# A change to a kernel

A Trainium2 kernel in raw Bass. Each change is traced through the code before it is run; then its result is given, and at the end why.

## The inputs

From the reference program:

~~~python
kernel_name = 'mk_gnn_ffn_d2_gnn_r32_2df3e9'
~~~

The reference program's inputs, by name, type and shape:

~~~text
x: float32 [3125, 256]
src: int32 [53125]
dst: int32 [53125]
edge_weight1: float32 [53125, 1]
L0_gnn_Wq: float32 [256, 256]
L0_gnn_Wk: float32 [256, 256]
L0_gnn_Wv: float32 [256, 256]
L0_gnn_Wp: float32 [256, 256]
L0_gnn_bp: float32 [256]
L0_gnn_ln1_g: float32 [256]
L0_gnn_ln1_b: float32 [256]
L0_gnn_ln2_g: float32 [256]
L0_gnn_ln2_b: float32 [256]
L0_gnn_W1: float32 [256, 1024]
L0_gnn_b1: float32 [1024]
L0_gnn_W2: float32 [1024, 256]
L0_gnn_b2: float32 [256]
L0_ffn_router_w: float32 [8, 256]
L0_ffn_w1: float32 [8, 256, 256]
L0_ffn_b1: float32 [8, 256]
L0_ffn_w2: float32 [8, 256, 256]
L0_ffn_b2: float32 [8, 256]
L1_gnn_W0: float32 [256, 256]
L1_gnn_b0: float32 [256]
L1_gnn_g0: float32 [256]
L1_gnn_beta0: float32 [256]
L1_gnn_W1: float32 [256, 256]
L1_gnn_b1: float32 [256]
L1_gnn_g1: float32 [256]
L1_gnn_beta1: float32 [256]
L1_ffn_Wr: float32 [256, 8]
L1_ffn_br: float32 [8]
L1_ffn_ln_g: float32 [8, 256]
L1_ffn_ln_b: float32 [8, 256]
L1_ffn_W1: float32 [8, 256, 1024]
L1_ffn_b1: float32 [8, 1024]
L1_ffn_W2: float32 [8, 1024, 256]
L1_ffn_b2: float32 [8, 256]
~~~

## The kernel

This version passes the check below. Parts that the changes do not touch are left out, as marked.

~~~python
import math
import numpy as np
import concourse.bass as bass
from concourse import mybir
from contextlib import ExitStack
F32 = mybir.dt.float32
F16 = mybir.dt.float16
F32R = mybir.dt.float32r
I32 = mybir.dt.int32
U16 = mybir.dt.uint16
ALU = mybir.AluOpType
ACT = mybir.ActivationFunctionType
AX = mybir.AxisListType
ALL_MAX = bass.bass_isa.ReduceOp.max
P = 128
N = 3125
D = 256
KD = D // P
NT = -(-N // P)
E = 53125
ET = -(-E // P)
# ... lines 22 to 27 stand in the diff
EPS = 1e-5
NEXP, TOPK = 8, 2
BT = 256
NBLK = (N * TOPK + NEXP * (BT - 1)) // BT
NSLOT = NBLK * BT
# ... lines 33 to 39 stand in the diff
GK = -(-(NT * -(-ET // GT) + 2 * GTURN) // P)
NG = GK * P
VW = D + HEADS
VWC = VW + 1
QW = HEADS * (HD + 1)
KVW = QW + D
# ... lines 46 to 50 left out
HS = 2 * QS
CHUNK = 6
WITHIN = "a window's tiles lie within the edges"
EXACT = 4096
HEAVY = E // EXACT
# ... lines 56 to 110 left out
class Chain:
    def __init__(self, eng, sem):
        self.eng, self.sem, self.n = eng, sem, 0
    def __call__(self, ins):
        ins.then_inc(self.sem, 1)
        self.n += 1
        self.eng.wait_ge(self.sem, self.n)
# ... lines 118 to 167 left out
def at(i, n=1):
    return bass.ds(i, n)
def column(ap, n):
    return ap[:, at(n)]
def finish_ln(k, tag):
    nc, ST = k["nc"], k["ST"]
    with ExitStack() as s:
        tmp = s.enter_context(nc.sbuf_tensor("ln_tmp" + tag, [P, 5, NT + 1], F32))
        msum, diff, m2, sq, std = (tmp[:, j, :] for j in range(5))
        var = k["VAR"][:]
        step = s.enter_context(nc.semaphore("ln_step" + tag))
        var_ready = s.enter_context(nc.semaphore("ln_var_ready" + tag))
        std_ready = s.enter_context(nc.semaphore("ln_std_ready" + tag))
        block = s.enter_context(nc.Block())
        @block.vector
        def _(dve):
            link = Chain(dve, step)
            dve.tensor_tensor(msum, ST[:, :, 1], ST[:, :, 4], ALU.add).then_inc(step, 1)
            dve.tensor_tensor(diff, ST[:, :, 1], ST[:, :, 4], ALU.subtract).then_inc(step, 1)
            link.n = 2
            link(dve.tensor_tensor(m2, ST[:, :, 2], ST[:, :, 5], ALU.add))
            link(dve.tensor_tensor(sq, diff, diff, ALU.mult))
            link(dve.tensor_scalar(m2, m2, 1.0 / D, None, ALU.mult))
            dve.scalar_tensor_tensor(out=var, in0=sq, scalar=0.25, in1=m2, op0=ALU.mult,
                                     op1=ALU.add).then_inc(var_ready, 1)
            dve.wait_ge(std_ready, 1)
            link(dve.reciprocal(k["RSTD"][:], std))
            link(dve.scalar_tensor_tensor(out=k["NMR"][:], in0=msum, scalar=-0.5, in1=k["RSTD"][:],
                                          op0=ALU.mult, op1=ALU.mult))
        @block.scalar
        def _(act):
            act.wait_ge(var_ready, 1)
            act.activation(std, var, ACT.Sqrt, bias=k["EPSC"][:, 0:1]).then_inc(std_ready, 1)
def front(k):
    nc, a, C, ST, X, QX = k["nc"], k["a"], k["C"], k["ST"], k["X"], k["QX"]
    TC = ETP // TCH
    PARTS = ((0, 6), (6, 15), (15, NT))
    HR = 4
    ident, ones = C[:, C_IDENT:C_IDENT + P], C[:, C_ONES:C_ONES + P]
    with ExitStack() as s:
        def sb(name, shape, dt=F32):
            return s.enter_context(nc.sbuf_tensor(name, shape, dt))
        def sem(name):
            return s.enter_context(nc.semaphore(name))
# ... lines 212 to 235 left out
        kv = [sb(f"kv_out{b}", [P, KVW]) for b in range(HR)]
        sq = [sb(f"qk_square{b}", [P, 2 * D]) for b in range(HR)]
# ... lines 238 to 254 left out
        var_ready, std_ready = sem("ln_var_ready0"), sem("ln_std_ready0")
# ... lines 256 to 328 left out
                dve.scalar_tensor_tensor(out=k["VAR"][:, lo:hi], in0=square, scalar=0.25, in1=m2, op0=ALU.mult,
                                         op1=ALU.add).then_inc(var_ready, 1)
# ... lines 331 to 334 left out
                link(dve.scalar_tensor_tensor(out=k["NMR"][:, lo:hi], in0=ln[:, 0, lo:hi], scalar=-0.5,
                                              in1=k["RSTD"][:, lo:hi], op0=ALU.mult, op1=ALU.mult))
            def begin(n):
                wait_if(dve, turned, n + 1 - HR)
                dve.tensor_scalar(hs[n % HR][:], X[:, n, :], k["RSTD"][:, n:n + 1], k["NMR"][:, n:n + 1], ALU.mult,
                                  ALU.add).then_inc(h_ready, 1)
# ... lines 341 to 478 left out
            link(dve.tensor_copy(srcf[:], k["SRC"][:]))
# ... lines 480 to 586 left out
def adjacency(k):
# ... lines 588 to 590 left out
    with ExitStack() as s:
        def sb(name, shape, dt=F32):
            return s.enter_context(nc.sbuf_tensor("adj_" + name, shape, dt))
        def sem(name):
            return s.enter_context(nc.semaphore("adj_" + name))
# ... lines 596 to 635 left out
        def _(dve):
# ... lines 637 to 639 left out
            wide = [P, CHUNK, P]
# ... lines 641 to 668 left out
        def _(pool):
            pool.partition_all_reduce(mostall[:], k["MOST"][:], P, ALL_MAX).then_inc(all_ready, 1)
            pool.memset(k["ACC"][:], 0.0)
            wide = [P, NT + 1, P]
# ... lines 673 to 698 left out
        def _(act):
# ... lines 700 to 702 left out
            def last_onehot(w, b):
                p = b % 2
                f, m, v0 = chunks_of(act, ENG.Activation, w)
                with act.Fori(0, m) as j:
# ... lines 707 to 709 left out
                    act.activation(far[p][:], countf[:], ACT.Square, scale=-1.0,
                                   bias=column(smod, t)).then_inc(far_ready[p], 1)
# ... lines 712 to 719 left out
            act.activation(bound[:, 0:2], mostall[:, 0:2], ACT.Sqrt).then_inc(root_ready, 1)
# ... lines 721 to 730 left out
    return eng.tensor_scalar(out, rows, column(k["RSTD"], n), column(k["NMR"], n), ALU.mult, ALU.add)
def heads(ap):
    return ap.rearrange("p (h c) -> p h c", c=HD + 1)
def group_of(nc, engine, table, u):
    packed, = table_values(nc, engine, table, u, [GPACK * (NT + 1) - 1])
    why = "the chip computed the table within these bounds"
    return (nc.s_assert_within(packed & (GPACK - 1), 0, ET, skip_runtime_bounds_check_because=why),
            nc.s_assert_within(packed >> (GPACK.bit_length() - 1), 0, NT, skip_runtime_bounds_check_because=why))
def attention_edges(k):
    nc, a, C, QX, ACC = k["nc"], k["a"], k["C"], k["QX"], k["ACC"]
    ident, where = C[:, C_IDENT:C_IDENT + P], k["WHERE"]
    ENG = mybir.EngineType
    RING = GTURN
    SOON = RING - 1
    with ExitStack() as s:
        def sb(name, shape, dt=F32):
# ... lines 747 to 754 stand in the diff
        oht = [sb(f"onehot_turned{q}", [P, GT, P]) for q in range(2)]
        prod = sb("qk_prod", [P, GT, QW])
        red = [sb(f"qk_sum{q}", [P, GT, HEADS]) for q in range(2)]
        wv = [spare[:, GT * (P * RING + VWC * v):GT * (P * RING + VWC * (v + 1))].rearrange("p (j c) -> p j c", c=VWC)
              for v in range(4)]
        pQ = [s.enter_context(nc.psum_tensor(f"p_edge_q{q}", [P, GT, 4 * P], F32)) for q in range(2)]
        pT = [s.enter_context(nc.psum_tensor(f"p_turned{q}", [P, 4, P], F32)) for q in range(2)]
        pA = [s.enter_context(nc.psum_tensor(f"p_sums{q}", [P, 4 * P], F32)) for q in range(2)]
        kv_in, idx_ready = [k[f"kv_in{r}"] for r in range(RING)], sem("idx_ready")
        tally = sem("tally")
# ... lines 765 to 775 left out
                    step(RING * i + r, r, i, False)
            return turns
# ... lines 778 to 783 stand in the diff
                    pool.indirect_dma_start(kv[r][:, j, :], None, a["kv"], bass.IndirectOffsetOnAxis(
                        ap=idx[r][:, j:j + 1], axis=0)).then_inc(kv_in[r], 16)
            over_pairs_of_tiles(pool, step)
        @block.vector
        def _(dve):
            def weigh(u, r):
                dve.wait_ge(exp_ready, u + 1)
                dve.tensor_tensor(wv[r % 4][:, :, 0:D].rearrange("p j (h c) -> p j h c", c=HD),
                                  kv[r][:, :, QW:KVW].rearrange("p j (h c) -> p j h c", c=HD),
                                  wv[r % 4][:, :, D:VW].unsqueeze(3).to_broadcast([P, GT, HEADS, HD]),
# ... lines 794 to 800 stand in the diff
                dve.wait_ge(acc_done, before)
                dve.tensor_tensor(ACC[:, at(w), :], ACC[:, at(w), :], pA[q][:, 0:VWC].unsqueeze(1),
                                  ALU.add).then_inc(acc_done, 1)
            def step(u, r, i, first):
                q = r % 2
                dve.wait_ge(kv_in[r], 16 * GT * (i + 1))
                dve.wait_ge(q_ready, u + 1)
                wait_if(dve, red_ready, u)
                dve.tensor_tensor(prod[:], kv[r][:, :, 0:QW], pQ[q][:, :, 0:QW], ALU.mult).then_inc(prod_ready, 1)
# ... lines 810 to 817 left out
                if not (first and r < 3):
                    accumulate(u - 3, 1 - q, u, u + 1)
# ... lines 820 to 826 stand in the diff
            accumulate(RING * n - 3, 1, RING * n, RING * n + 1)
            accumulate(RING * n - 2, 0, RING * n + 1, RING * n + 2)
            accumulate(RING * n - 1, 1, RING * n + 2, RING * n + 3)
        @block.scalar
        def _(act):
            def onehots(u, r, q):
                t, w = group_of(nc, ENG.Activation, k["GROUPS"], u)
                wait_if(act, oh_ready, u - 1)
                for j in range(GT):
                    ins = act.activation(dist[q][:, j, :], where[:, at(w), :].squeeze(1), ACT.Square, scale=-1.0,
                                         bias=column(k["DST"], t + j))
# ... lines 838 to 842 left out
            def copy_turned(u, q):
                act.wait_ge(turned, u + 1)
                wait_if(act, q_ready, u - 1)
                act.copy(oht[q][:], pT[q][:, 0:GT, :]).then_inc(oht_ready, 1)
            def step(u, r, i, first):
# ... lines 848 to 852 left out
                for j in range(GT):
                    ins = act.activation(wv[r % 4][:, j, D:VW], red[q][:, j, :], ACT.Exp, scale=1.0 / math.sqrt(HD),
                                         bias=column(k["BIAS"], t + j))
# ... lines 856 to 866 left out
        def _(pe):
# ... lines 868 to 893 left out
            pe.sem_inc(sums_ready, 2)
# ... lines 895 to 902 left out
def attention_max(k):
# ... lines 904 to 906 left out
    with ExitStack() as s:
        def sb(name, shape, dt=F32):
            return s.enter_context(nc.sbuf_tensor("amax_" + name, shape, dt))
        def sem(name):
            return s.enter_context(nc.semaphore("amax_" + name))
# ... lines 912 to 923 stand in the diff
        block = s.enter_context(nc.Block())
        def over_edge_tiles(eng, step_of):
            groups = eng.value_load(k["MAXRUNS"][0:1, 0:1], min_val=1, max_val=NG)
            tiles = eng.value_load(k["MAXRUNS"][0:1, 1:2], min_val=1, max_val=GT)
# ... lines 928 to 931 left out
        def _(pool):
            def tile(v, g, j):
                t, _ = group_of(nc, mybir.EngineType.Pool, k["GROUPS"], g)
                pool.wait_ge(tile_done, v + 1)
                pool.sem_inc(tally, 1)
                pool.tensor_copy(idx[:], k["SRC"][:, at(t + j)]).then_inc(idx_ready, 1)
                pool.wait_ge(idx_ready, v + 1)
                pool.sem_inc(tally, 1)
# ... lines 940 to 945 stand in the diff
            def tile(v, g, j):
                def then(ins, n):
                    ins.then_inc(step, 1)
                    dve.wait_ge(step, STEPS * v + n)
                t, w = group_of(nc, mybir.EngineType.DVE, k["GROUPS"], g)
                then(dve.tensor_scalar(oh[:], iota, column(C, C_WBASE + w), column(k["DST"], t + j), ALU.add,
                                       ALU.is_equal), 1)
                dve.sem_inc(oh_ready, 1)
# ... lines 954 to 956 left out
                dve.wait_ge(kv_in, 16 * v + 16)
                dve.wait_ge(q_ready, v + 1)
                then(dve.tensor_tensor(prod[:], kv[:, 0:QW], pQ[:, 0:QW], ALU.mult), 3)
                then(dve.tensor_reduce(score[:], heads(prod[:]), AX.X, ALU.add), 4)
# ... lines 961 to 967 stand in the diff
                then(dve.tensor_reduce(best[:, 4:8], pC[1][:], AX.X, ALU.max), 6)
                then(dve.tensor_tensor(most[:, at(w), :], most[:, at(w), :], best[:].unsqueeze(1), ALU.max), 7)
                dve.sem_inc(tile_done, 1)
            dve.sem_inc(tile_done, 1)
            dve.memset(most[:], -FAR).then_inc(step, 1)
            dve.wait_ge(step, 1)
            dve.sem_inc(step, -1)
# ... lines 975 to 979 left out
        def _(pe):
            def tile(v, g, j):
# ... lines 982 to 985 left out
                pe.matmul(pQ[:, 0:QW], oht[:], QX[:, at(w), :].squeeze(1), start=True, stop=True).then_inc(q_ready, 1)
# ... lines 987 to 991 left out
def attention_out(k):
    nc, a, C, X, ACC, R, ST = k["nc"], k["a"], k["C"], k["X"], k["ACC"], k["R"], k["ST"]
    ident = C[:, C_IDENT:C_IDENT + P]
    with ExitStack() as s:
        def sb(name, shape, dt=F32):
            return s.enter_context(nc.sbuf_tensor(name, shape, dt))
        def sem(name):
            return s.enter_context(nc.semaphore(name))
# ... lines 1000 to 1029 left out
                dve.scalar_tensor_tensor(out=part[b][:].unsqueeze(1), in0=X[:, at(n), :], scalar=column(k["RSTD"], n),
                                         in1=pO[b][:, 0:D].unsqueeze(1), op0=ALU.mult,
                                         op1=ALU.add).then_inc(part_ready, 1)
# ... lines 1033 to 1035 left out
                dve.scalar_tensor_tensor(out=R[:, at(n), :], in0=part[b][:].unsqueeze(1), scalar=column(k["NMR"], n),
                                         in1=bp[:].unsqueeze(1), op0=ALU.add, op1=ALU.add).then_inc(r_ready, 1)
# ... lines 1038 to 1074 left out
def ffn_blocks(k, ln2):
    nc, a, C, X, R, ST = k["nc"], k["a"], k["C"], k["X"], k["R"], k["ST"]
    ident = C[:, C_IDENT:C_IDENT + P]
    hidden = FFN
    HC, BR = hidden // P, BT // P
# ... lines 1080 to 1087 left out
    with ExitStack() as s:
        def sb(what, shape, dt=F32):
            return s.enter_context(nc.sbuf_tensor("ffn" + what, shape, dt))
        def sem(what):
            return s.enter_context(nc.semaphore("ffn" + what))
# ... lines 1093 to 1100 left out
        pY = [[s.enter_context(nc.psum_tensor(f"ffn_p_y{b}{r}", [P, 4 * P], F32)) for r in range(BR)]
# ... lines 1102 to 1107 left out
        small_step, spread, var_ready, std_ready = sem("_small_step"), sem("_spread"), sem("_var"), sem("_std")
        ln2_in, ln2_added = sem("_ln2_in"), sem("_ln2_added")
        early_normed, early_scaled, early_x = sem("_early_normed"), sem("_early_scaled"), sem("_early_x")
        heavy = Heavy(k, s, pY[1][0], pY[1][1])
# ... lines 1112 to 1165 left out
                dve.scalar_tensor_tensor(out=k["VAR"][:, 0:EARLY], in0=sq, scalar=0.25, in1=m2, op0=ALU.mult,
                                         op1=ALU.add).then_inc(var_ready, 1)
# ... lines 1168 to 1171 left out
                link(dve.scalar_tensor_tensor(out=k["NMR"][:, 0:EARLY], in0=small[:, 0, :], scalar=-0.5, in1=rstd,
                                              op0=ALU.mult, op1=ALU.mult))
# ... lines 1174 to 1267 left out
class Logits:
    def __init__(self, k, stack, layer, chunks_, tiles):
        nc = k["nc"]
        self.k, self.layer, self.chunks, self.tiles = k, layer, chunks_, tiles
        tag = f"logits{layer}_"
        def sem(name):
            return stack.enter_context(nc.semaphore(tag + name))
# ... lines 1275 to 1282 left out
    def tensor(self, pe, x_ready):
        X, C = self.k["X"], self.k["C"]
# ... lines 1285 to 1319 left out
class Heavy:
# ... lines 1321 to 1323 left out
        def sb(name, shape, dt=F32):
            return stack.enter_context(nc.sbuf_tensor("heavy_" + name, shape, dt))
# ... lines 1326 to 1332 left out
    def vector(self, dve):
        k, C = self.k, self.k["C"]
        link = Chain(dve, self.step)
        wide = [P, HEAVY, NT]
# ... lines 1337 to 1362 left out
    def sync(self, sp):
# ... lines 1364 to 1374 left out
        sp.wait_ge(self.written, 32 * HEAVY)
    def tensor(self, pe):
        C = self.k["C"]
# ... lines 1378 to 1382 left out
        pe.matmul(self.pS[:, NT:NT + HEAVY], ones, self.mine[:], start=True, stop=True).then_inc(self.summed, 1)
def heavy_row(nc, eng, k, h):
    return eng.value_load(k["HEAVY_ROWS"][0:1, h:h + 1], min_val=0, max_val=NT * P - 1)
# ... lines 1386 to 1390 left out
def ffn(k):
    nc, X, R, ST = k["nc"], k["X"], k["R"], k["ST"]
    finish_ln(k, "1")
    with ExitStack() as s:
        ln2 = s.enter_context(nc.sbuf_tensor("ln2_rows", [P, 2, D], F32))
        ffn_blocks(k, ln2)
        finish_ln(k, "2")
        early = 12
        normed = s.enter_context(nc.semaphore("normed"))
# ... lines 1400 to 1405 stand in the diff
            logits.sync(sp)
        @block.tensor
# ... lines 1408 to 1410 left out
        def _(act):
            for c, part in chunks_:
                for n in range(part.start, part.stop):
                    ins = act.activation(R[:, n, :], R[:, n, :], ACT.Identity, bias=k["NMR"][:, n:n + 1],
                                         scale=k["RSTD"][:, n:n + 1])
                ins.then_inc(normed, 1)
# ... lines 1417 to 1422 stand in the diff
            link = Chain(dve, step_done)
            for c, part in chunks_:
                dve.wait_ge(normed, c + 1)
                link(dve.tensor_tensor(R[:, part, :], R[:, part, :],
                                       ln2[:, 0:1, :].to_broadcast([P, part.stop - part.start, D]), ALU.mult))
# ... lines 1428 to 1435 stand in the diff
    byexp, bytok = [P, NT, NEXP], [P, NEXP, NT]
    tag = f"route{layer}_"
    with ExitStack() as s:
        def sb(name, shape, dt=F32):
            return s.enter_context(nc.sbuf_tensor(tag + name, shape, dt))
        def sem(name):
            return s.enter_context(nc.semaphore(tag + name))
        rbias = sb("b", [P, NT * NEXP])
        lg, prob, cand, hit1, hit2 = (sb(n, byexp) for n in ("logits", "prob", "cand", "hit1", "hit2"))
        top = sb("top", [P, NT])
        m1, m2, rank, wsum = (sb(n, [P, NT]) for n in ("first", "second", "rank", "wsum"))
        member, cum, slot = sb("member", bytok), k["RUN"], sb("slot", byexp)
        before = sb("before", bytok)
# ... lines 1449 to 1463 left out
        def _(dve):
            def wide(v):
# ... lines 1466 to 1539 left out
def second_ln(k):
    nc = k["nc"]
    with ExitStack() as s:
        std = s.enter_context(nc.sbuf_tensor("std2", [P, NT + 1], F32))
        std_ready, step = s.enter_context(nc.semaphore("std2_ready")), s.enter_context(nc.semaphore("ln2_step"))
# ... lines 1545 to 1559 left out
        def sb(name, shape, dt=F32):
            return stack.enter_context(nc.sbuf_tensor(tag + name, shape, dt))
# ... lines 1562 to 1567 left out
        self.first, self.by = sb("first_tile", [1, NB]), sb("needed_by", [1, NGRP, NB])
# ... lines 1569 to 1574 left out
        link = Chain(dve, self.step)
# ... lines 1576 to 1580 left out
        link(dve.scalar_tensor_tensor(out=self.cut[:, 1, :], in0=self.cut[:, 0, :], scalar=-float(BT), in1=ends,
                                      op0=ALU.add, op1=ALU.min))
# ... lines 1583 to 1590 left out
        link(dve.scalar_tensor_tensor(out=self.tiles[:], in0=self.expert[:, 0:1].to_broadcast([P, 2]), scalar=-float(NT),
                                      in1=self.count[:], op0=ALU.mult, op1=ALU.add))
        link(dve.tensor_scalar(self.tiles[:], self.tiles[:], 0.0, float(NT - 1), ALU.max, ALU.min))
        link(dve.scalar_tensor_tensor(out=self.key[:], in0=self.tiles[:, 0:1], scalar=float(TILES), in1=self.tiles[:, 1:2],
                                      op0=ALU.mult, op1=ALU.add))
        link(dve.tensor_scalar(self.key[:], self.key[:], float(P), pid, ALU.mult, ALU.add))
        link(dve.scalar_tensor_tensor(out=self.key[:], in0=self.past[:], scalar=float(TILES * TILES * P), in1=self.key[:],
                                      op0=ALU.mult, op1=ALU.add))
        dve.tensor_scalar(self.diag[:], ident, self.key[:, 0:1], None, ALU.mult).then_inc(self.diag_ready, 1)
        link(dve.scalar_tensor_tensor(out=self.tiles[:, 1:2], in0=self.past[:], scalar=float(P), in1=self.tiles[:, 1:2],
                                      op0=ALU.mult, op1=ALU.add))
# ... lines 1602 to 1605 left out
        link(dve.scalar_tensor_tensor(out=self.word[:], in0=self.expert[:], scalar=64.0, in1=pid, op0=ALU.mult,
                                      op1=ALU.add))
# ... lines 1608 to 1638 left out
    X, own = k["X"], slice(GN * g, GN * g + GN)
# ... lines 1640 to 1652 left out
def experts(k, layer):
    nc, a, C, X, ST = k["nc"], k["a"], k["C"], k["X"], k["ST"]
    ident = C[:, C_IDENT:C_IDENT + P]
    hidden, affine, name, tag = (D, FFN)[layer], layer == 1, f"experts{layer}", f"experts{layer}_"
    HC, BR = hidden // P, BT // P
# ... lines 1658 to 1662 left out
    RING = 8
    with ExitStack() as s:
        def sb(what, shape, dt=F32):
            return s.enter_context(nc.sbuf_tensor(tag + what, shape, dt))
        def sem(what):
            return s.enter_context(nc.semaphore(tag + what))
        pack = k["PACK"] = [sb(f"pack{b}", [P, SIZE]) for b in range(2)]
        pack_in = k["PACK_IN"] = [sem(f"pack_in{b}") for b in range(2)]
        normed = sb("normed", [P, NT, D]) if layer else k["R"][:, 0:NT, :]
# ... lines 1672 to 1679 left out
        sums, warm = [sb(f"sum{b}", [P, D]) for b in range(RING)], sb("warm", [P, 1])
        pT = s.enter_context(nc.psum_tensor(tag + "p_turned", [P, KD, BT], F32))
        pH = [s.enter_context(nc.psum_tensor(f"{tag}p_hidden{c}", [P, 4 * P], F32)) for c in range(NH)]
        pY = [[s.enter_context(nc.psum_tensor(f"{tag}p_y{b}{r}", [P, 4 * P], F32)) for r in range(BR)]
# ... lines 1684 to 1690 left out
        back_in = [k[f"y_in{own_or_first(n)}"] for n in range(NT)]
        scattered = [k[f"scattered{layer}_{g}"] for g in range(NGRP)]
# ... lines 1693 to 1698 stand in the diff
        block = s.enter_context(nc.Block())
        slots_in = a["slots_in"].rearrange("(j r p) d -> j p r d", p=P, r=BR)
# ... lines 1701 to 1706 left out
        def _(sp):
            def load_rows(j, b, used):
# ... lines 1709 to 1711 left out
                sp.sem_inc(tally, 1)
                sp.wait_ge(landed, group)
                sp.sem_inc(tally, 1)
                sp.dma_start(rows[b][:], slots_in[at(slot)].squeeze(0)).then_inc(rows_in[b], 16)
                return e
            def load_rest(e, b):
                sp.dma_start(rest[b][:], a[name][at(e), :, G:SIZE].squeeze(0)).then_inc(rest_in[b], 16)
            def store(j, b, ready):
                slot, _ = block_of(nc, mybir.EngineType.SP, k, j)
                sp.wait_ge(y_ready, ready)
                sp.sem_inc(tally, 1)
                sp.dma_start(slots_out[at(slot)].squeeze(0), y[b][:]).then_inc(y_out[b], 16)
            def light_step(j, b, i, first, last):
                load_rows(j + 1, 1 - b, j)
                _, e = block_of(nc, mybir.EngineType.SP, k, j)
                if not first:
                    sp.wait_ge(y_ready, j - 1)
                    sp.sem_inc(tally, 1)
# ... lines 1730 to 1791 left out
        def _(dve):
# ... lines 1793 to 1803 left out
            def step(j, b, i, first, last):
# ... lines 1805 to 1808 left out
                wait_if(dve, y_out[b], 16 * i if not first else 0)
# ... lines 1810 to 1817 left out
            def add_second(n):
                dve.wait_ge(first_done, n - GN * POOLED0 + 1)
                dve.scalar_tensor_tensor(out=X[:, n, :], in0=back[:, n, 1, :], scalar=k["W12"][:, n, 1:2],
                                         in1=sums[n % RING][:], op0=ALU.mult, op1=ALU.add).then_inc(x_ready, 1)
            def spread_of(n):
                if n < GN * POOLED0:
# ... lines 1824 to 1833 stand in the diff
                normalised(n)
            order.vector(dve)
# ... lines 1836 to 1843 left out
            for n in range(GN * POOLED0):
                spread_of(n)
            sums_of = (add_first, add_second, spread_of)
            for n in range(GN * POOLED0, NT + len(sums_of) - 1):
# ... lines 1848 to 1853 stand in the diff
                _, e = block_of(nc, mybir.EngineType.Activation, k, j)
                act.copy(pack[b][:, 0:G], every[:, at(e), :].squeeze(1)).then_inc(copied, 1)
            def step(j, b, i, first, last):
                if layer:
                    if not first:
# ... lines 1859 to 1862 left out
                for h in range(HC):
                    act.wait_ge(hidden_done, HC * j + h + 1)
                    act.activation(hid[b][:, h, :], pH[h % NH][:, 0:BT], ACT.Gelu,
                                   bias=pack[b][:, B1 + h:B1 + h + 1]).then_inc(gelu_done, 1)
                if not layer and not (isinstance(j, int) and j == 0):
                    store(j - 1, 1 - b, j)
            def store(j, b, ready):
                slot, _ = block_of(nc, mybir.EngineType.Activation, k, j)
                act.wait_ge(y_ready, ready)
                act.dma_start(slots_out[at(slot)].squeeze(0), y[b][:]).then_inc(y_out[b], 16)
# ... lines 1873 to 1884 left out
                add_residual(2 * GN, 4 * GN)
            n = over_blocks(act, step)
# ... lines 1887 to 1892 stand in the diff
                pe.wait_ge(rows_in[b], 16 * (half[0] + 1))
                wait_if(pe, tT_ready, j)
# ... lines 1895 to 1926 left out
def moe(k, layer):
    nc = k["nc"]
    with ExitStack() as s:
        for name, shape, dt in (("W12", [P, NT, TOPK], F32), ("SLOT", [P, NT, TOPK], I32),
                                ("CSLOT", [P, NT, TOPK], I32), ("EPAIRS", [1, 1], I32), ("RUN", [P, NEXP, NT], F32),
                                ("ENDS", [P, NEXP + 1], F32), ("ADJ", [P, NEXP], F32), ("BINC", [P, NEXP], F32),
                                ("ORDER", [1, NB], I32), ("NEED", [1, NGRP], I32), ("WHEN", [1, NB], I32),
                                ("RSTD2", [P, NT + 1], F32), ("NMR2", [P, NT + 1], F32)):
            k[name] = s.enter_context(nc.sbuf_tensor(f"{name}_{layer}", shape, dt))
        moe_route(k, layer)
# ... lines 1937 to 1944 stand in the diff
    pid, index = C[:, C_WCOL:C_WCOL + 1], C[:, C_COUNT:C_COUNT + NO]
    EARLY = HS // P
    COUNT, FIRST = (EARLY, NT - EARLY), (0, EARLY)
# ... lines 1948 to 1956 left out
    RING, SUMS = 4, 8
    HC, BR = FFN // P, BT // P
# ... lines 1959 to 1964 left out
    with ExitStack() as s:
        def sb(name, shape, dt=F32):
            return s.enter_context(nc.sbuf_tensor("ge_" + name, shape, dt))
        def sem(name):
            return s.enter_context(nc.semaphore("ge_" + name))
# ... lines 1970 to 1976 left out
        ring = sb("y", [P, RING, D])
# ... lines 1978 to 1981 left out
        gap, warm = sb("gap", [P, NT]), sb("warm", [P, 1])
        with ExitStack() as graph:
# ... lines 1984 to 1986 left out
            wide = [own(f"counts_wide{b}", [P, HS], F32R) for b in range(2)]
# ... lines 1988 to 2000 left out
        normed = zT[:].rearrange("p c t -> p (c t)").rearrange("p (n d) -> p n d", d=D)
# ... lines 2002 to 2012 left out
        lg, cand, hit1, hit2, slot = ([v[:, 0:COUNT[ph], :] for ph in range(2)] for v in
                                      (carve(EARLY, NEXP) for _ in range(5)))
        top1, top2, rank = ([v[:, 0:COUNT[ph]] for ph in range(2)] for v in (carve(EARLY) for _ in range(3)))
        member, cum, before = ([carve(NEXP, COUNT[ph]) for ph in range(2)] for _ in range(3))
# ... lines 2017 to 2025 left out
        limit, end, begin, last, first, key, past, full, early, pos, shift, word, unit = (carve(1) for _ in range(13))
# ... lines 2027 to 2043 left out
        deg_done, r_ready, step, spread = sem("deg_done"), sem("r_ready"), sem("step"), sem("spread")
        cleared, biased, totals_ready = sem("sums_cleared"), sem("bias_added"), sem("totals_ready")
        spares_ready = sem("spares_ready")
        var_ready, std_ready, normal = sems("var", 4), sems("std", 4), sems("normal", 4)
# ... lines 2048 to 2058 left out
        landed, tally, pack_in, rows_in = sem("landed"), sem("tally"), sems("pack_in", 2), sems("rows_in", 2)
# ... lines 2060 to 2157 left out
        def _(act):
# ... lines 2159 to 2181 left out
            def deviation(q):
                h = q % 2
                act.wait_ge(var_ready[q], 1)
                act.activation(small[h][:, 4, :], k["VAR"][:, SPAN[h][0]:SPAN[h][1]], ACT.Sqrt,
                               bias=k["EPSC"][:, 0:1]).then_inc(std_ready[q], 1)
# ... lines 2187 to 2206 left out
            def input_deviations(ph):
                lo, hi = SPAN[ph]
                act.wait_ge(x_var, ph + 1)
                act.activation(small[ph][:, 4, :], k["VAR"][:, lo:hi], ACT.Sqrt,
                               bias=k["EPSC"][:, 0:1]).then_inc(x_std, 1)
                act.wait_ge(x_square, ph + 1)
                act.activation(small[ph][:, 3, :], k["RSTD2"][:, lo:hi], ACT.Sqrt,
                               bias=k["EPSC"][:, 0:1]).then_inc(x_std2, 1)
# ... lines 2215 to 2245 left out
            def step_of(j, b, i):
                if not (isinstance(j, int) and j < 2):
                    act.wait_ge(e_done, j - 1)
                for h in range(HC):
                    act.wait_ge(hidden_done, HC * j + h + 1)
                    act.activation(hid[b][:, h, :], pH[h % NH][:, 0:BT], ACT.Gelu,
                                   bias=pack[b][:, B1 + h:B1 + h + 1]).then_inc(gelu_done, 1)
# ... lines 2253 to 2272 left out
        def _(pool):
# ... lines 2274 to 2276 left out
            for i in range(2 * NT):
                layer, n = i // NT, i % NT
                pool.wait_ge(high_ready, i + 1)
                pool.tensor_tensor(ylo[:, n, :], y[i % RING], yhi[:, n, :].bitcast(F32), ALU.subtract).then_inc(low_ready, 1)
                pool.tensor_tensor(R[:, n, :], y[i % RING], brows[layer][:, 0, :], ALU.add).then_inc(biased, 1)
            for ph in range(2):
                pool.wait_ge(slots_ready, 2 * ph + 1)
                units = [u for u in range(UNITS) if SPAN[ph][0] <= UNIT_LO[u] < SPAN[ph][1]]
                for u in units:
                    for n in range(UNIT_LO[u], UNIT_LO[u + 1]):
                        pool.wait_ge(normed_ready, n + 1)
                        for j in range(TOPK):
                            pool.indirect_dma_start(a["slots_in"], bass.IndirectOffsetOnAxis(
                                ap=k["SLOT"][:, n, j:j + 1], axis=0), normed[:, n, :], None).then_inc(scattered[u], 16)
                    if u > units[0]:
                        pool.wait_ge(scattered[u - 1], 16 * TOPK * (UNIT_LO[u] - UNIT_LO[u - 1]))
                        pool.sem_inc(landed, 1)
                pool.wait_ge(scattered[units[-1]], 16 * TOPK * (UNIT_LO[units[-1] + 1] - UNIT_LO[units[-1]]))
                pool.sem_inc(landed, 1)
            pool.wait_ge(order_ready, 2)
            pool.wait_ge(slots_ready, 4)
            for g in range(NGRP):
                turns = pool.value_load(k["NEED"][0:1, g:g + 1], min_val=1, max_val=NO // 2 - 1)
                pool.wait_ge(y_out[0], 16 * (turns + 1))
                pool.sem_inc(tally, 1)
                pool.wait_ge(y_out[1], 16 * turns)
                pool.sem_inc(tally, 1)
                for n in range(GN * g, min(GN * g + GN, NT)):
                    for j in range(TOPK):
                        pool.indirect_dma_start(back[j][:, n, :], None, a["slots_out"], bass.IndirectOffsetOnAxis(
                            ap=k["CSLOT"][:, n, j:j + 1], axis=0)).then_inc(back_in[n], 16)
                if g < POOLED1:
                    pool_sums(pool, k, g, back, back_in, 2, weighed, pooled, weights_ready, 1)
# ... lines 2310 to 2316 stand in the diff
                                  ALU.add).then_inc(z_ready, 1)
            def round_y(i):
# ... lines 2319 to 2341 left out
            def take(q, lo, hi):
                for j in TAKE[q][lo:hi]:
                    n = FIRST[q % 2] + j
                    bank, off, _ = place_of(q % 2, j)
                    dve.scalar_tensor_tensor(out=R[:, n, :], in0=bank[:, off:off + D], scalar=k["INVDEG"][:, n:n + 1],
                                             in1=R[:, n, :], op0=ALU.mult, op1=ALU.add).then_inc(r_ready, 1)
# ... lines 2348 to 2352 left out
            def variance(h, ready):
                lo, hi = SPAN[h]
                st = ST[:, lo:hi, :]
                msum, diff, m2, sq = (small[h][:, j, :] for j in range(4))
# ... lines 2357 to 2361 left out
                dve.scalar_tensor_tensor(out=k["VAR"][:, lo:hi], in0=sq, scalar=0.25, in1=m2, op0=ALU.mult,
                                         op1=ALU.add).then_inc(ready, 1)
# ... lines 2364 to 2369 left out
                link(dve.scalar_tensor_tensor(out=k["NMR"][:, SPAN[h][0]:SPAN[h][1]], in0=small[h][:, 0, :], scalar=-0.5,
                                              in1=rstd, op0=ALU.mult, op1=ALU.mult))
# ... lines 2372 to 2377 left out
                    dve.tensor_scalar(R[:, n, :], R[:, n, :], k["RSTD"][:, n:n + 1], k["NMR"][:, n:n + 1], ALU.mult,
                                      ALU.add).then_inc(normal[q], 1)
# ... lines 2380 to 2403 left out
            def second_factors(ph):
                lo, hi = SPAN[ph]
                std = small[ph][:, 3, :]
# ... lines 2407 to 2410 left out
            def choose(ph):
# ... lines 2412 to 2416 left out
                bias = rbias[:, NEXP * lo:NEXP * hi].rearrange("p (t e) -> p t e", e=NEXP)
# ... lines 2418 to 2420 left out
                                       by_tile(k["NMR"][:, lo:hi]), ALU.mult))
# ... lines 2422 to 2633 left out
            for m in range(NT - 3):
                round_y(m + 2)
# ... lines 2636 to 2641 stand in the diff
            widen_totals(0)
            round_y(NT - 1)
# ... lines 2644 to 2959 left out
def spread(row):
# ... lines 2961 to 2969 left out
def layout(inputs):
# ... lines 2971 to 2976 left out
    return {
# ... lines 2978 to 2986 left out
        "rbias1": spread(np.tile(i["L1_ffn_br"], NT)),
# ... lines 2988 to 2994 left out
def program(nc, a):
    with ExitStack() as life:
        k = {"nc": nc, "a": a}
        def keep(name, shape, dt=F32, until=life):
            k[name] = until.enter_context(nc.sbuf_tensor(name + "_kept", shape, dt))
# ... lines 3000 to 3009 left out
        with ExitStack() as gnn:
# ... lines 3011 to 3014 left out
            with ExitStack() as att:
# ... lines 3016 to 3027 left out
                keep("COUNTF", [P, QS], F32, att)
                keep("NOUGHT", [P, P], F16, att)
                keep("SMOD", [P, ETP + CHUNK], F32, att)
                keep("KEY", [P, ETP + CHUNK], F32, att)
                front(k)
# ... lines 3033 to 3040 stand in the diff
            moe(k, 0)
            recycle_semaphores(nc)
# ... lines 3043 to 3056 left out
~~~

## The check

Each version is built for the chip and then run in the instruction-level simulator with its race detector on. The run must end, and the outputs must be finite and agree with the reference within bounds. A version can fail by a data race, a semaphore race, a deadlock, NaN or inf, wrong values, a read of memory that it has not written, or a refusal by the build. The simulator fills memory that was never written with NaN and refuses most reads of bytes that still belong to an earlier tile. The race detector takes semaphore waits and drains, with what follows from them, as order. Queue order serves between TensorE's matmuls and transposes, except in the row-tile case below; on another engine it does not order a compute instruction's write after an earlier compute instruction's read, whatever the distance. It also counts as data races, when nothing orders them, two engines on one PSUM bank and 32-partition quadrant, reads included; two matmuls from different row tiles of one tiling mode into one bank and quadrant; and two Pool instructions in which different Q7 cores both read or both write the same 16 partitions, the cores being counted from each operand's start partition. A wait on an engine's compute instruction covers its earlier compute instructions. Most reads of SBUF or PSUM bytes last written under another tensor's name are refused, padding included.

## Change 1, to the kernel above

~~~diff
--- before.py
+++ after.py
@@ -22,6 +22,7 @@
 ETP = ET + 4
 GT = 2
 GTURN = 8
+SOONER = 4
 GPACK = 512
 HEADS, HD = 8, 32
 FFN = 1024
@@ -33,7 +34,7 @@
 NB = NBLK + 2
 GN = 4
 NGRP = -(-NT // GN)
-POOLED0, POOLED1 = 4, 5
+POOLED0, POOLED1 = 3, 5
 TILES = 32
 TOGETHER = 4 * GN
 PAD_DST = NT * P
@@ -747,8 +748,7 @@
             return s.enter_context(nc.sbuf_tensor(name, shape, dt))
         def sem(name):
             return s.enter_context(nc.semaphore(name))
-        kv = [sb(f"kv_pair{r}", [P, GT, KVW]) for r in range(RING)]
-        idx = [sb(f"gather_idx{r}", [P, GT], I32) for r in range(RING)]
+        kv, idx = [k["KVRING"][:, r] for r in range(RING)], [k["IDXRING"][:, r] for r in range(RING)]
         spare = k["R"][:].rearrange("p n d -> p (n d)")
         oh = [spare[:, GT * P * r:GT * P * (r + 1)].rearrange("p (j q) -> p j q", q=P) for r in range(RING)]
         dist = [sb(f"dst_distance{q}", [P, GT, P]) for q in range(2)]
@@ -778,6 +778,8 @@
         @block.gpsimd
         def _(pool):
             def step(u, r, i, first):
+                if first and r < SOONER:
+                    return
                 pool.wait_ge(idx_ready, u + 1)
                 pool.sem_inc(tally, 1)
                 for j in range(GT):
@@ -794,7 +796,7 @@
                                   ALU.mult).then_inc(wv_ready, 1)
             def fetch(u, r):
                 t, _ = group_of(nc, ENG.DVE, k["GROUPS"], u)
-                dve.tensor_copy(idx[r][:], k["SRC"][:, at(t, GT)]).then_inc(idx_ready, 1)
+                dve.tensor_copy(idx[r], k["SRC"][:, at(t, GT)]).then_inc(idx_ready, 1)
             def accumulate(u, q, sums, before):
                 _, w = group_of(nc, ENG.DVE, k["GROUPS"], u)
                 dve.wait_ge(sums_ready, sums)
@@ -820,7 +822,8 @@
             for v in range(4):
                 dve.memset(wv[v][:, :, VW:VWC], 1.0)
             dve.sem_inc(acc_done, 4)
-            for u in range(SOON):
+            dve.sem_inc(idx_ready, SOONER)
+            for u in range(SOONER, SOON):
                 fetch(u, u)
             n = over_pairs_of_tiles(dve, step)
             weigh(RING * n - 1, RING - 1)
@@ -912,12 +915,13 @@
         idx, kv = sb("idx", [P, 1], I32), sb("kv", [P, KVW])
         oh, oht, pen = sb("onehot", [P, P]), sb("onehot_turned", [P, P]), sb("penalty", [P, P])
         prod, score = sb("prod", [P, QW]), sb("score", [P, HEADS])
-        cand, best = sb("candidates", [P, HEADS, P]), sb("best", [P, HEADS])
+        cand, best = k["R"][:, 0:HEADS * P // D, :].rearrange("p n d -> p (n d)").rearrange("p (h q) -> p h q", q=P), sb(
+            "best", [P, HEADS])
         most = sb("most", [P, NT + 1, HEADS])
         pT = s.enter_context(nc.psum_tensor("amax_p_turned", [P, 4 * P], F32))
         pQ = s.enter_context(nc.psum_tensor("amax_p_q", [P, 4 * P], F32))
         pC = [s.enter_context(nc.psum_tensor(f"amax_p_cand{b}", [P, 4, P], F32)) for b in range(2)]
-        idx_ready, tally, kv_in = sem("idx_ready"), sem("tally"), k["amax_kv_in"]
+        idx_ready, tally, kv_in, ring_ready = sem("idx_ready"), sem("tally"), k["amax_kv_in"], sem("ring_ready")
         oh_ready, turned, oht_ready, q_ready = sem("oh_ready"), sem("turned"), sem("oht_ready"), sem("q_ready")
         cand_ready, cand_turned, tile_done, step = (sem("cand_ready"), sem("cand_turned"), sem("tile_done"),
                                                     sem("step"))
@@ -940,6 +944,15 @@
                 pool.indirect_dma_start(kv[:], None, a["kv"], bass.IndirectOffsetOnAxis(
                     ap=idx[:, 0:1], axis=0)).then_inc(kv_in, 16)
             over_edge_tiles(pool, tile)
+            for u in range(SOONER):
+                t, _ = group_of(nc, mybir.EngineType.Pool, k["GROUPS"], u)
+                pool.tensor_copy(k["IDXRING"][:, u], k["SRC"][:, at(t, GT)]).then_inc(ring_ready, 1)
+            for u in range(SOONER):
+                pool.wait_ge(ring_ready, u + 1)
+                pool.sem_inc(tally, 1)
+                for j in range(GT):
+                    pool.indirect_dma_start(k["KVRING"][:, u, j, :], None, a["kv"], bass.IndirectOffsetOnAxis(
+                        ap=k["IDXRING"][:, u, j:j + 1], axis=0)).then_inc(k[f"kv_in{u}"], 16)
         @block.vector
         def _(dve):
             STEPS = 7
@@ -961,7 +974,7 @@
                 then(dve.tensor_scalar(score[:], score[:], 1.0 / math.sqrt(HD), column(k["BIAS"], t + j), ALU.mult,
                                        ALU.add), 5)
                 wide = [P, HEADS, P]
-                dve.tensor_tensor(cand[:], pen[:].unsqueeze(1).to_broadcast(wide),
+                dve.tensor_tensor(cand, pen[:].unsqueeze(1).to_broadcast(wide),
                                   score[:].unsqueeze(2).to_broadcast(wide), ALU.add).then_inc(cand_ready, 1)
                 dve.wait_ge(cand_turned, v + 1)
                 dve.tensor_reduce(best[:, 0:4], pC[0][:], AX.X, ALU.max)
@@ -1400,6 +1413,9 @@
         step_done, x_ready = s.enter_context(nc.semaphore("ffn_step")), s.enter_context(nc.semaphore("ffn_x_ready"))
         chunks_ = [(c, slice(lo, hi)) for c, (lo, hi) in enumerate(((early, 17), (17, 21), (21, NT)))]
         logits = Logits(k, s, 0, chunks_, list(range(NT)))
+        moments = s.enter_context(nc.sbuf_tensor("ffn_ln_moments", [P, 5, NT + 1], F32))
+        var_ready, std_ready = s.enter_context(nc.semaphore("ffn_ln_var")), s.enter_context(nc.semaphore("ffn_ln_std"))
+        spread = s.enter_context(nc.semaphore("ffn_ln_spread"))
         block = s.enter_context(nc.Block())
         @block.sync
         def _(sp):
@@ -1417,6 +1433,8 @@
                 logits.scalar(act, slice(4 * c, 4 * c + 4))
             for _, part in chunks_:
                 logits.scalar(act, part)
+            act.wait_ge(var_ready, 1)
+            act.activation(moments[:, 4, :], k["VAR"][:], ACT.Sqrt, bias=k["EPSC"][:, 0:1]).then_inc(std_ready, 1)
             logits.finish(act)
         @block.vector
         def _(dve):
@@ -1428,8 +1446,21 @@
                 dve.tensor_tensor(X[:, part, :], X[:, part, :], R[:, part, :], ALU.add).then_inc(x_ready, 1)
                 dve.wait_ge(x_ready, c + 1)
                 for n in range(part.start, part.stop):
-                    dve.bn_stats(ST[:, n, :], X[:, n, :])
-    finish_ln(k, "3")
+                    dve.bn_stats(ST[:, n, :], X[:, n, :]).then_inc(spread, 1)
+            dve.wait_ge(spread, NT - early)
+            msum, diff, m2, sq, std = (moments[:, j, :] for j in range(5))
+            link(dve.tensor_tensor(msum, ST[:, :, 1], ST[:, :, 4], ALU.add))
+            link(dve.tensor_tensor(diff, ST[:, :, 1], ST[:, :, 4], ALU.subtract))
+            link(dve.tensor_tensor(m2, ST[:, :, 2], ST[:, :, 5], ALU.add))
+            link(dve.tensor_tensor(sq, diff, diff, ALU.mult))
+            link(dve.tensor_scalar(m2, m2, 1.0 / D, None, ALU.mult))
+            dve.wait_ge(normed, len(chunks_))
+            dve.scalar_tensor_tensor(out=k["VAR"][:], in0=sq, scalar=0.25, in1=m2, op0=ALU.mult,
+                                     op1=ALU.add).then_inc(var_ready, 1)
+            dve.wait_ge(std_ready, 1)
+            link(dve.reciprocal(k["RSTD"][:], std))
+            link(dve.scalar_tensor_tensor(out=k["NMR"][:], in0=msum, scalar=-0.5, in1=k["RSTD"][:], op0=ALU.mult,
+                                          op1=ALU.mult))
 def moe_route(k, layer):
     nc, a, C = k["nc"], k["a"], k["C"]
     tri, ones = (C[:, c:c + P] for c in (C_TRI, C_ONES))
@@ -1693,6 +1724,8 @@
         tally, residual, gain_ready = sem("tally"), sem("residual"), sem("gain_ready")
         gain = sb("gain", [P, NT])
         weighed, pooled = sem("weighed"), sem("pooled")
+        moments = sb("ln_moments", [P, 5, NT + 1])
+        ln_step, var_ready, std_ready, spread = sem("ln_step"), sem("ln_var"), sem("ln_std"), sem("ln_spread")
         order = Order(k, s, tag, pY[1][0], pY[1][1])
         normed_ready, landed = sem("normed_ready"), sem("landed")
         rstd, nmr = (k["RSTD2"], k["NMR2"]) if layer else (k["RSTD"], k["NMR"])
@@ -1824,10 +1857,25 @@
                     dve.wait_ge(pooled, TOPK * (n // GN + 1))
                 else:
                     dve.wait_ge(x_ready, n - GN * POOLED0 + 1)
-                dve.bn_stats(ST[:, n, :], X[:, n, :])
+                dve.bn_stats(ST[:, n, :], X[:, n, :]).then_inc(spread, 1)
             def normalised(n):
                 dve.tensor_scalar(normed[:, n, :], X[:, n, :], rstd[:, n:n + 1], nmr[:, n:n + 1], ALU.mult,
                                   ALU.add).then_inc(normed_ready, 1)
+            def finish_moments():
+                link = Chain(dve, ln_step)
+                dve.wait_ge(spread, NT)
+                msum, diff, m2, sq, std = (moments[:, j, :] for j in range(5))
+                link(dve.tensor_tensor(msum, ST[:, :, 1], ST[:, :, 4], ALU.add))
+                link(dve.tensor_tensor(diff, ST[:, :, 1], ST[:, :, 4], ALU.subtract))
+                link(dve.tensor_tensor(m2, ST[:, :, 2], ST[:, :, 5], ALU.add))
+                link(dve.tensor_tensor(sq, diff, diff, ALU.mult))
+                link(dve.tensor_scalar(m2, m2, 1.0 / D, None, ALU.mult))
+                dve.scalar_tensor_tensor(out=k["VAR"][:], in0=sq, scalar=0.25, in1=m2, op0=ALU.mult,
+                                         op1=ALU.add).then_inc(var_ready, 1)
+                dve.wait_ge(std_ready, 1)
+                link(dve.reciprocal(k["RSTD"][:], std))
+                link(dve.scalar_tensor_tensor(out=k["NMR"][:], in0=msum, scalar=-0.5, in1=k["RSTD"][:], op0=ALU.mult,
+                                              op1=ALU.mult))
             if not layer:
                 dve.tensor_scalar(gain[:], rstd[:, 0:NT], 1.0, None, ALU.add).then_inc(gain_ready, 1)
             for n in range(2 * GN):
@@ -1848,6 +1896,8 @@
                 for late, part in reversed(list(enumerate(sums_of))):
                     if GN * POOLED0 <= n - late < NT:
                         part(n - late)
+            if not layer:
+                finish_moments()
         @block.scalar
         def _(act):
             def copy_weights(j, b):
@@ -1887,6 +1937,9 @@
             if not layer:
                 store(2 * n, 0, 2 * n + 1)
                 add_residual(4 * GN, NT)
+                act.activation(warm[:], k["EPSC"][:], ACT.Sqrt)
+                act.wait_ge(var_ready, 1)
+                act.activation(moments[:, 4, :], k["VAR"][:], ACT.Sqrt, bias=k["EPSC"][:, 0:1]).then_inc(std_ready, 1)
         @block.tensor
         def _(pe):
             def turn(j, b):
@@ -1937,8 +1990,6 @@
         if layer:
             second_ln(k)
         experts(k, layer)
-        if layer == 0:
-            finish_ln(k, "4")
 def graph_and_experts(k):
     nc, a, C, X, R, ST = k["nc"], k["a"], k["C"], k["X"], k["R"], k["ST"]
     ident, ones, tri = (C[:, c:c + P] for c in (C_IDENT, C_ONES, C_TRI))
@@ -2310,7 +2361,7 @@
         @block.vector
         def _(dve):
             link = Chain(dve, step)
-            heavy = [heavy_row(nc, dve, k, h) for h in range(HEAVY)]
+            heavy = []
             def make_z(n):
                 wait_if(dve, turned, n - 1)
                 dve.tensor_scalar(z[n % 2], X[:, n, :], k["RSTD"][:, n:n + 1], k["NMR"][:, n:n + 1], ALU.mult,
@@ -2636,6 +2687,8 @@
                 if m + 4 < NT:
                     make_z(m + 4)
                 add_up(m + 1)
+                if m < HEAVY:
+                    heavy.append(heavy_row(nc, dve, k, m))
             fill_spares(0)
             add_up(NT - 2)
             add_up(NT - 1)
@@ -3033,8 +3086,11 @@
                 keep("ACC", [P, NT + 1, VWC], F32, att)
                 keep("WHERE", [P, NT + 1, P], F32, att)
                 adjacency(k)
-                attention_max(k)
-                attention_edges(k)
+                with ExitStack() as ring:
+                    keep("KVRING", [P, GTURN, GT, KVW], F32, ring)
+                    keep("IDXRING", [P, GTURN, GT], I32, ring)
+                    attention_max(k)
+                    attention_edges(k)
                 attention_out(k)
             recycle_semaphores(nc)
             ffn(k)
~~~

### Trace

1. The hunks, in order.
- Constants: SOONER = 4 is new, and POOLED0 goes from 4 to 3.
- attention_edges: kv and idx become views of KVRING and IDXRING. Pool skips r < 4 of the first trip. DVE adds 4 to idx_ready and fetches u = 4..6 only.
- attention_max: cand moves into R, ring_ready is new, and Pool appends four index copies and eight gathers on kv_in0..3.
- ffn: finish_ln "3" moves into the block, with moments, var_ready, std_ready and spread.
- experts: the same for finish_ln "4" (layer 0), with ln_step.
- moe drops its call. graph_and_experts spreads the heavy row loads over a loop. program allocates the rings.

2. First gathers. NT is 25, KVW = 8*33+256 = 520. For u = 0, Pool copies two columns of SRC into IDXRING[:, 0] and increments ring_ready to 1. It then runs `pool.wait_ge(ring_ready, u + 1)` and issues two gathers of [P, 520] rows. Each adds 16 to kv_in0, making 32. For u = 3 the wait is 4 and kv_in3 reaches 32. A gather reads indices only after the copy completed. The index operand `k["IDXRING"][:, u, j:j + 1]` is [P, 1] int32, and the destination row of 520 floats is contiguous. Indirect DMA from Pool is legal.

3. Does attention_edges count them once? DVE waits `16 * GT * (i + 1)` = 32 on kv_in[0] at u = 0, met only by both early gathers, since Pool returns for r < 4 when first. At i = 1 the wait is 64, which needs the two gathers of u = 8 as well. For r = 4..7 nothing early is added, and 32 comes from the ordinary step. The full count covers both DMAs, so no partial count is used.

4. idx_ready. DVE adds 4, then fetches 4, 5, 6 for 5, 6, 7. Pool's first real wait is u = 4, value 5, met by sem_inc plus the copy for slot 4. Copies finish in order on DVE. The fetch that fills slot 7 is made in the loop, giving 8, as before. For u = 8 the value 9 needs the fetch into slot 0. The loop's fetch line is left out, but SOON is still 7, so its target is unchanged. Slot 0's index bytes were read by the early gather, whose completion DVE took with kv_in[0] >= 32. That closes the write after read across the two blocks.

5. Can the early gathers collide with anything? They are issued before attention_edges begins. Slots 0..3 of KVRING are touched next by DVE after kv_in. DVE's first fetches write IDXRING slots 4..6, which are other bytes. Both tensors live in the `ring` stack around both calls, so no other tensor receives those bytes. a["kv"] is already gathered from by the preceding loop in the same Pool stream.

6. Space for the ring. It takes 8*2*520*4 = 33280 bytes plus 64, and is now present in attention_max too. attention_max's own tensors come to roughly 6 KiB after cand leaves. attention_edges keeps dist, oht and prod of about 6 KiB beside the same ring. The peak barely moves.

7. cand in R: `HEADS * P // D` = 4, so R[:, 0:4, :] gives 1024 floats, seen as [P, 8, 128]. DVE writes all of it before cand_ready. The reader on PE is left out. The next write follows `dve.wait_ge(cand_turned, v + 1)` of the previous tile. No printed line in that block uses R otherwise, and attention_edges takes R as spare only in its own block. The name written and read is the same R.

8. ffn counts. Chunks are 12..16, 17..20 and 21..24, 13 tiles in all, each adding one to spread. `dve.wait_ge(spread, NT - early)` is 13, the whole sum. Columns 0..11 of ST must come from ffn_blocks, whose lines are left out. The removed finish_ln read the same columns, including column 25. Each of the five moment operations is followed by a Chain wait, so sq and m2 are complete before VAR is formed.

9. Is RSTD overwritten while ACT still scales R with it? `dve.wait_ge(normed, len(chunks_))` is 3, after the last Identity of the last chunk. Further, std_ready comes from an ACT instruction behind those. DVE takes reciprocal only after it. ACT waits var_ready after its logits parts, and those depend on x_ready, which DVE gives before the moments. No cycle is found. Logits.finish is left out.

10. experts, with POOLED0 = 3. The first loop takes spread_of for 0..11, waiting pooled 2, 4, 6. The second runs n = 12..26. Its stages handle 12..24, and x_ready waits go from 1 to 13, with first_done likewise `n - 12 + 1`. The pieces sum to 12+13 = 25, the value of `dve.wait_ge(spread, NT)`. Tiles 12..15 now go from Pool to DVE.

11. Could those four tiles have a shared gather semaphore? back_in uses own_or_first(n), whose body is left out, as is add_first. TOGETHER stays 16, equal to the old GN*POOLED0 and no longer to the new 12. If that constant sets which tiles share, a per-tile wait at 12..15 could be met by other gathers. The printed lines do not show this, so it remains an uncertainty and not a finding. ACT's add_residual(2*GN, 4*GN) still covers tile 12..15, and the last call covers 16..24.

12. finish_moments hazards. DVE's earlier reads of RSTD in normalised and gain precede the bn_stats waited on through spread. ACT's residual reads, if any, precede its Sqrt, and DVE writes RSTD after std_ready. The moments are therefore behind both. ACT needs var_ready only after all its residual work, so DVE's tile sums never wait on that Sqrt. warm is [P, 1] and unread in the printed lines, and EPSC's declaration is left out. Each activation is SBUF to SBUF. The local name spread hides the module function only where no printed line calls it.

13. Heavy rows. HEAVY = 53125 // 4096 = 12, and the loop has NT - 3 = 22 trips, so all 12 are appended at m = 0..11. A use before trip m would index an empty list at build time. Printed uses before that point do not exist, and the functions that use heavy are left out. The values come from HEAVY_ROWS, and none of the printed lines here write it.

14. Growth of 520 bytes in ffn and in experts is small, and the totals cannot be formed. Four extra semaphores at each place are likewise small against the 256 on the core, of which some are reserved.

15. Weighing. No printed line yields a fault. The riskiest new access is the early gather into KVRING across the block boundary, closed by `dve.wait_ge(kv_in[r], 16 * GT * (i + 1))` together with Pool's return for first and r < SOONER. The residual risk sits with POOLED0 = 3 against TOGETHER = 16, which would appear as a race. The forecast is a pass.

Verdict before the run: it passes the check (chance of passing: 74 in 100).

### Result

The version passed the check.

## Why change 1 passed

A near version failed with a data race:

~~~text
RaceCondition: Single-core race (core 0)
READ(ST_kept) without proper synchronization with prior op WRITE(ST_kept) which is DVE instruction #2247, but this READ is only synchronized with DVE instructions through #2246.
Prior Instruction I-7315 : DVE BNStats wait:S[ffn_x_ready]>=3 out=[dt.float32@ST_kept_set+126:[[156, 128], [1, 6]]] in=[dt.float32@X_kept_set+5376:[[6656, 128], [1, 256]]] 
Current Instruction I-7319 : DVE TensorTensor out=[dt.float32@ffn_ln_moments_set:[[130, 128], [1, 26]]] in=[dt.float32@ST_kept_set+1:[[156, 128], [6, 26]], dt.float32@ST_kept_set+4:[[156, 128], [6, 26]]] op=AluOpType.add  update:S[ffn_step]++1
~~~

From that version to this one:

~~~diff
--- before.py
+++ after.py
@@ -1416,4 +1416,5 @@
         moments = s.enter_context(nc.sbuf_tensor("ffn_ln_moments", [P, 5, NT + 1], F32))
         var_ready, std_ready = s.enter_context(nc.semaphore("ffn_ln_var")), s.enter_context(nc.semaphore("ffn_ln_std"))
+        spread = s.enter_context(nc.semaphore("ffn_ln_spread"))
         block = s.enter_context(nc.Block())
         @block.sync
@@ -1446,5 +1447,6 @@
                 dve.wait_ge(x_ready, c + 1)
                 for n in range(part.start, part.stop):
-                    dve.bn_stats(ST[:, n, :], X[:, n, :])
+                    dve.bn_stats(ST[:, n, :], X[:, n, :]).then_inc(spread, 1)
+            dve.wait_ge(spread, NT - early)
             msum, diff, m2, sq, std = (moments[:, j, :] for j in range(5))
             link(dve.tensor_tensor(msum, ST[:, :, 1], ST[:, :, 4], ALU.add))
@@ -1724,5 +1726,5 @@
         weighed, pooled = sem("weighed"), sem("pooled")
         moments = sb("ln_moments", [P, 5, NT + 1])
-        ln_step, var_ready, std_ready = sem("ln_step"), sem("ln_var"), sem("ln_std")
+        ln_step, var_ready, std_ready, spread = sem("ln_step"), sem("ln_var"), sem("ln_std"), sem("ln_spread")
         order = Order(k, s, tag, pY[1][0], pY[1][1])
         normed_ready, landed = sem("normed_ready"), sem("landed")
@@ -1856,5 +1858,5 @@
                 else:
                     dve.wait_ge(x_ready, n - GN * POOLED0 + 1)
-                dve.bn_stats(ST[:, n, :], X[:, n, :])
+                dve.bn_stats(ST[:, n, :], X[:, n, :]).then_inc(spread, 1)
             def normalised(n):
                 dve.tensor_scalar(normed[:, n, :], X[:, n, :], rstd[:, n:n + 1], nmr[:, n:n + 1], ALU.mult,
@@ -1862,4 +1864,5 @@
             def finish_moments():
                 link = Chain(dve, ln_step)
+                dve.wait_ge(spread, NT)
                 msum, diff, m2, sq, std = (moments[:, j, :] for j in range(5))
                 link(dve.tensor_tensor(msum, ST[:, :, 1], ST[:, :, 4], ALU.add))
~~~

The easiest place to break is the move of the `finish_ln` arithmetic into the block that issues `bn_stats`. In `ffn`, `dve.wait_ge(spread, NT - early)` waits for 25 - 12 = 13 increments, one per `bn_stats(...).then_inc(spread, 1)`, before `ST[:, :, 1]` is read.

The near version lacked both. Its last DVE wait before the moments was `x_ready` >= 3, which covers instructions through #2246. The `bn_stats` of tile 21 (#2247, `ST_kept_set+126`, 126 = 6 * 21) was not covered, and neither were tiles 22 to 24. The first `TensorTensor` reads all 26 columns, so the checker refused it.

The deciding rule comes from the message and the check: Vector queue order does not order a read after an earlier write. The Vector engine page agrees: its DRAIN does not make a same-engine read-after-write safe.

In `experts`, the `x_ready` wait for tile 24 precedes its `bn_stats`, so `dve.wait_ge(spread, NT)` is needed there too; the near version's run stopped before showing this (not run). In the kernel before the change, `finish_ln` opened a `nc.Block()` of its own, and that boundary is what likely separated write from read.

On a chip. No chip run of this version is shown, and a pass in the simulator leaves that open.

The trace in hindsight. The forecast was right. Steps 8 and 10 decided it by recounting both `spread` targets, 5 + 4 + 4 = 13 and 12 + 13 = 25. They treated these as counts to reach and did not say that without the waits the `ST` reads race; step 15 named the ring gather as riskiest instead.

Step 14 is false in "Four extra semaphores at each place": `ffn` gains three (`var_ready`, `std_ready`, `spread`), `experts` four.

Steps 4, 7, 8, 9, 11, 12 and 13 leaned on left-out lines. The pass settles, for the check, the doubt over `POOLED0` = 3 beside `TOGETHER` = 16, and the early use of `heavy`.

To carry over. When arithmetic moves from a block of its own into the block whose Vector instructions write its inputs, check that a wait covers the last of those writes; a wait placed before them, or queue order, does not.
